# A change to a kernel

A Trainium2 kernel in Tile for eight cores. Each change is traced through the code before it is run; then its result is given, and at the end why.

## The reference

~~~python
import numpy as np
import jax
import jax.numpy as jnp
def _softmax(x, axis=-1):
    return jax.nn.softmax(x, axis=axis)
def _gelu(x):
    return jax.nn.gelu(x, approximate=True)
def _silu(x):
    return jax.nn.silu(x)
def _sigmoid(x):
    return jax.nn.sigmoid(x)
def _layernorm(x, axis=-1, eps=1e-05):
    m = jnp.mean(x, axis=axis, keepdims=True)
    v = jnp.var(x, axis=axis, keepdims=True)
    return (x - m) / jnp.sqrt(v + eps)
def _scatter_add(tgt, idx, src, axis=0):
    return tgt.at[idx].add(src)
def _segment_sum(src, seg, n):
    return jax.ops.segment_sum(src, seg, n)
kernel_name = 'mk_cond_resid_d1_seqx_r2_324d77'
def setup_float32(seed: int=0):
    np.random.seed(seed)
    _w = jnp.asarray
    def _rec_inputs():
        import jax
        import jax.numpy as jnp
        _rk = jax.random.key(0)
        x = 7.22e-05 + 1 * jax.random.normal(jax.random.fold_in(_rk, 1), (16, 512, 1024), jnp.float32)
        _lenS = 512 - jax.random.randint(jax.random.fold_in(_rk, 7), (16,), 0, max(1, 512 // 4) + 1, jnp.int32)
        _lenS2 = 512 - jax.random.randint(jax.random.fold_in(_rk, 8), (16,), 0, max(1, 512 // 4) + 1, jnp.int32)
        cond_2048 = jax.random.bernoulli(jax.random.fold_in(_rk, 11), 0.5063, (16, 1024)).astype(jnp.float32)
        return (x, cond_2048)
    x, cond_2048 = _rec_inputs()
    def _L0_cond_setup():
        import jax, jax.numpy as jnp
        import numpy as np
        NH = 8
        NEG = -1e+30
        key = jax.random.key(0)
        k1, k2, k3, k4 = jax.random.split(key, 4)
        B, D, T = (4, 512, 1024)
        x = jax.random.normal(k1, (B, D, T), dtype=jnp.float32)
        mask = jax.random.randint(k2, (B, T), 0, 2).astype(jnp.float32)
        lim = float(np.sqrt(6.0 / (D + D)))
        Wq = jax.random.uniform(k3, (D, D), dtype=jnp.float32, minval=-lim, maxval=lim)
        Wo = jax.random.uniform(k4, (D, D), dtype=jnp.float32, minval=-lim, maxval=lim)
        return {'x': x, 'mask': mask, 'Wq': Wq, 'Wo': Wo}
    _L0_cond_all = _L0_cond_setup()
    _L0_cond_in = {k: v for k, v in _L0_cond_all.items() if k in ('Wq', 'Wo')}
    del _L0_cond_all
    return {'x': x, 'cond_2048': cond_2048, 'L0_cond_Wq': _L0_cond_in['Wq'], 'L0_cond_Wo': _L0_cond_in['Wo']}
def reference_float32(x, cond_2048, L0_cond_Wq, L0_cond_Wo):
    import jax
    import jax.numpy as jnp
    def _L0_cond_ref(x, mask, Wq, Wo):
        import jax, jax.numpy as jnp
        import numpy as np
        NH = 8
        NEG = -1e+30
        B, D, T = x.shape
        dk = D // NH
        scale = 1.0 / jnp.sqrt(jnp.asarray(dk, x.dtype))
        xt = jnp.transpose(x, (0, 2, 1))
        q = xt @ Wq.T
        qh = q.reshape(B, T, NH, dk).transpose(0, 2, 1, 3)
        scores = scale * jnp.einsum('bhqd,bhkd->bhqk', qh, qh)
        cmask = mask[:, None, None, :]
        rmask = mask[:, None, :, None]
        logits = (scores * cmask + (1.0 - cmask) * NEG) * rmask
        attn = jax.nn.softmax(logits, axis=-1)
        ctx = jnp.einsum('bhqk,bhkd->bhqd', attn, qh)
        ctx = ctx.transpose(0, 2, 1, 3).reshape(B, T, D)
        out = ctx @ Wo.T
        return jnp.transpose(out, (0, 2, 1))
    x = x + _L0_cond_ref(x, cond_2048, L0_cond_Wq, L0_cond_Wo)
    return x
_drawn_inputs = setup_float32
def setup_float32(seed=0):
    import zlib
    import numpy as np
    out = dict(_drawn_inputs(seed))
    spreads = {}
    factors = {}
    for name, (base, spread) in spreads.items():
        noise = np.random.default_rng([zlib.crc32(name.encode()), seed]).standard_normal(out[name].shape)
        drawn = base * np.exp(spread * noise) if base else spread * noise
        out[name] = jnp.asarray(drawn.astype(out[name].dtype))
    for name, factor in factors.items():
        out[name] = (out[name] * factor).astype(out[name].dtype)
    return out
def setup_inputs():
    return {k: jnp.asarray(v).astype(jnp.bfloat16) for k, v in setup_float32(0).items()}
def reference(**inputs):
    out = reference_float32(**{k: v.astype(jnp.float32) for k, v in inputs.items()})
    return jax.tree.map(lambda v: v.astype(jnp.bfloat16), out)
~~~

## The kernel

This version passes the check below.

~~~python
import numpy as np
from concourse import mybir
from concourse.libnrt import get_dma_mask_from_physical, logical_to_physical_core_id
BF = mybir.dt.bfloat16
F16 = mybir.dt.float16
F32 = mybir.dt.float32
I32 = mybir.dt.int32
U16 = mybir.dt.uint16
U32 = mybir.dt.uint32
AF = mybir.ActivationFunctionType
ALU = mybir.AluOpType
AX = mybir.AxisListType
ET = mybir.EngineType
NB = 2
H = 8
DK = 64
D = 512
T = 1024
NS = 576
NSG = 641
MCOL = NSG
UCOL = 0
SCALE = 0.125
QC = [[(0, 128), (128, 192), (320, 256)], [(0, 192), (192, 256), (448, 128)]]
TC = [[(0, 192), (192, 336), (528, 496)], [(0, 304), (304, 464), (768, 256)]]
TG = [[192, 336, 498], [306, 468, 258]]
NSW = 128
def input_shard_spec():
    return {
        "x": (("core_a", "core_b", "hbm"), None, None),
        "cond_2048": (("core_a", "core_b", "hbm"), None),
    }
def _consts():
    p = np.arange(128)
    cols = {}
    parts = []
    at = 0
    def put(name, a):
        nonlocal at
        a = np.asarray(a, dtype=np.float32)
        cols[name] = (at, at + a.shape[1])
        parts.append(a)
        at += a.shape[1]
    put("ident", np.eye(128))
    put("upper", (p[:, None] < p[None, :]))
    put("half", np.stack([np.broadcast_to(((p % 16) // 8 == h)[None, :], (128, 128)) for h in range(2)], 1).reshape(128, 256))
    put("sel", np.stack([(p[:, None] == 2 * np.arange(64)[None, :] + h) for h in range(2)], 1).reshape(128, 128))
    put("iota16", np.broadcast_to(np.arange(16)[None], (128, 16)))
    ic = np.concatenate([np.arange(36), np.arange(32, 36), [0]])
    put("iotac", np.broadcast_to(ic[None], (128, 41)))
    put("tval", p[:, None] * 8 + np.arange(8)[None])
    put("slot", np.stack([p, 128 + p, 256 + p, 384 + p, 512 + p % 64], 1))
    return np.concatenate(parts, 1).astype(np.float16), cols
def kernel(tc, ins, outs):
    nc = tc.nc
    out = outs[0]
    x_in, m_in, wq_in, wo_in = ins["x"], ins["cond_2048"], ins["L0_cond_Wq"], ins["L0_cond_Wo"]
    carr, cc_cols = _consts()
    ctab = nc.inline_tensor(carr)
    from contextlib import ExitStack
    es = ExitStack()
    with es:
        recvp = es.enter_context(tc.sbuf_pool(name="recv", bufs=1))
        cp = es.enter_context(tc.sbuf_pool(name="const", bufs=1))
        wp = es.enter_context(tc.sbuf_pool(name="work", bufs=1))
        xp = es.enter_context(tc.sbuf_pool(name="xi", bufs=5))
        bp = es.enter_context(tc.sbuf_pool(name="batch", bufs=2))
        pp = es.enter_context(tc.sbuf_pool(name="probs", bufs=4))
        ps_s = es.enter_context(tc.psum_pool(name="ps_s", bufs=2))
        ps_v = es.enter_context(tc.psum_pool(name="ps_v", bufs=2))
        ps_m = es.enter_context(tc.psum_pool(name="ps_m", bufs=2))
        NCH = NB * 6
        recv = [recvp.tile([128, 7, 2 * TC[k // 6][k // 2 % 3][1]], BF, name=f"recv{k}") for k in range(NCH - 4)]
        for k, old in ((8, 4), (9, 5), (10, 2), (11, 3)):
            recv.append(recv[old][:, :, 0:2 * TC[1][k // 2 % 3][1]])
        mk = cp.tile([128, NB, 8], BF, name="mk")
        ct = cp.tile([128, carr.shape[1]], F16, name="ct")
        xs = [wp.tile([128, 4, T], BF, name=f"x{b}") for b in range(NB)]
        wq = xp.tile([128, 4, D], BF, name="wq", tag="xi")
        wo = xp.tile([128, 4, D], BF, name="wo", tag="xi")
        with tc.manual_schedule(engines={ET.SP}):
            nc.sync.dma_start(out=mk[:], in_=m_in.rearrange("b (p j) -> p b j", j=8))
            nc.sync.dma_start(out=ct[:], in_=ctab[:, :])
            for pr in range(2):
                nc.sync.dma_start(out=xs[0][:, 2 * pr:2 * pr + 2], in_=x_in[0, 256 * pr:256 * (pr + 1), :].rearrange("(a p) t -> p a t", p=128))
                nc.sync.dma_start(out=wq[:, :, 256 * pr:256 * pr + 256], in_=wq_in.rearrange("(a p) i -> p a i", p=128)[:, :, 256 * pr:256 * pr + 256])
            for pr in range(2):
                nc.sync.dma_start(out=xs[1][:, 2 * pr:2 * pr + 2], in_=x_in[1, 256 * pr:256 * (pr + 1), :].rearrange("(a p) t -> p a t", p=128))
            nc.sync.dma_start(out=wo[:], in_=wo_in.rearrange("(a p) i -> p a i", p=128))
        def cst(name, lo=0, hi=None):
            a, b = cc_cols[name]
            return ct[:, a + lo:(b if hi is None else a + hi)]
        junk = cp.tile([128, 128], BF, name="junk")
        nc.vector.memset(junk[:].bitcast(U32), 0)
        one8 = cp.tile([128, 8], F32, name="one8")
        nc.vector.memset(one8[:], 1.0)
        onem = cp.tile([128, 128], F16, name="onem")
        nc.vector.memset(onem[:], 1.0)
        ident = cp.tile([128, 128], BF, name="ident")
        wqT = cp.tile([128, 4, D], BF, name="wqT")
        woT = cp.tile([128, 4, D], BF, name="woT")
        V = [wp.tile([128, 5, 4, 130], BF, name=f"V{b}") for b in range(NB)]
        qT = [wp.tile([128, 4, NS], BF, name=f"qT{b}") for b in range(NB)]
        oc = [wp.tile([128, 2, NS + 1, 2], BF, name=f"oc{b}") for b in range(NB)]
        def clear_pads(b):
            nc.gpsimd.memset(V[b][:, 4].rearrange("p a b -> p (a b)").bitcast(U32), 0)
        def warm(n):
            for _ in range(n):
                wt = ps_v.tile([128, 512], F32, name="wt", tag="pv")
                nc.tensor.matmul(wt[:], lhsT=junk[:, 0:128], rhs=junk[:].unsqueeze(1).to_broadcast([128, 4, 128]), start=True, stop=True)
        cs = cp.tile([128, NB, 8], F16, name="cs")
        rowtot = cp.tile([128, NB], F16, name="rowtot")
        offs = cp.tile([128, 2, NB], F32, name="offs")
        vi = cp.tile([128, NB, 8], I32, name="vi")
        ab = cp.tile([128, 2, NB, 8], I32, name="ab")
        abf = cp.tile([128, 2, NB, 8], F16, name="abf")
        tm = cp.tile([128, NB, 8], F16, name="tm")
        gidx = [cp.tile([128, 41], U16, name=f"gidx{b}") for b in range(NB)]
        uidx = [[cp.tile([128, -(-TG[b][c] // 16)], U16, name=f"uidx{b}_{c}") for c in range(3)] for b in range(NB)]
        valid = cp.tile([128, NB, 5], F32, name="valid")
        vm = cp.tile([128, NB, 8], F16, name="vm")
        def number_slots():
            for b in range(NB):
                nc.vector.tensor_tensor_scan(out=cs[:, b], data0=one8[:], data1=mk[:, b], initial=0.0, op0=ALU.mult, op1=ALU.add)
            nc.vector.tensor_copy(out=rowtot[:], in_=cs[:, :, 7])
            off = ps_m.tile([128, 2, NB], F32, name="off", tag="m")
            nc.tensor.matmul(off[:, 0], lhsT=cst("upper"), rhs=rowtot[:], start=True, stop=True)
            nc.tensor.matmul(off[:, 1], lhsT=onem[:], rhs=rowtot[:], start=True, stop=True)
            nc.vector.tensor_tensor(out=tm[:], in0=mk[:], in1=cst("tval").unsqueeze(1).to_broadcast([128, NB, 8]), op=ALU.mult)
            nc.vector.tensor_copy(out=ident[:], in_=cst("ident"))
            nc.vector.tensor_copy(out=offs[:], in_=off[:])
            nc.vector.scalar_tensor_tensor(out=vi[:], in0=cs[:], scalar=-1.0, in1=offs[:, 0].unsqueeze(2).to_broadcast([128, NB, 8]), op0=ALU.add, op1=ALU.add)
            nc.vector.tensor_scalar(out=ab[:, 0], in0=vi[:], scalar1=4, scalar2=None, op0=ALU.arith_shift_right)
            nc.vector.tensor_scalar(out=ab[:, 1], in0=vi[:], scalar1=15, scalar2=None, op0=ALU.bitwise_and)
            nc.vector.tensor_copy(out=abf[:], in_=ab[:])
        bmr = [cp.tile([128, 8, 8, 16], F16, name=f"bmr{b}") for b in range(NB)]
        am = [cp.tile([128, 8, 41], F16, name=f"am{b}") for b in range(NB)]
        um = [cp.tile([128, 2, 128], F16, name=f"um{b}") for b in range(NB)]
        def gather_digits(b):
            bm = cp.tile([128, 8, 16], F16, name=f"bm{b}")
            nc.vector.tensor_tensor(out=bm[:], in0=cst("iota16").unsqueeze(1).to_broadcast([128, 8, 16]), in1=abf[:, 1, b].unsqueeze(2).to_broadcast([128, 8, 16]), op=ALU.is_equal)
            nc.vector.tensor_tensor(out=am[b][:], in0=cst("iotac").unsqueeze(1).to_broadcast([128, 8, 41]), in1=abf[:, 0, b].unsqueeze(2).to_broadcast([128, 8, 41]), op=ALU.is_equal)
            nc.vector.tensor_tensor(out=bm[:], in0=bm[:], in1=tm[:, b].unsqueeze(2).to_broadcast([128, 8, 16]), op=ALU.mult)
            nc.vector.tensor_copy(out=bmr[b][:], in_=bm[:].unsqueeze(2).to_broadcast([128, 8, 8, 16]))
        def gather_index_sum(b, gp):
            for j in range(8):
                nc.tensor.matmul(gp, lhsT=bmr[b][:, j].rearrange("p a c -> p (a c)"), rhs=am[b][:, j], start=j == 0, stop=j == 7)
        def output_digits(b):
            nc.vector.scalar_tensor_tensor(out=vm[:, b], in0=vi[:, b], scalar=1.0, in1=mk[:, b], op0=ALU.add, op1=ALU.mult)
            for h in range(2):
                nc.vector.tensor_tensor(out=um[b][:, h].rearrange("p (a j) -> p a j", j=8), in0=vm[:, b].unsqueeze(1).to_broadcast([128, 16, 8]), in1=cst("half", 128 * h, 128 * h + 128).rearrange("p (a j) -> p a j", j=8), op=ALU.mult)
        def gather_index_store(b, gp):
            nc.vector.tensor_copy(out=gidx[b][:], in_=gp)
        def output_index_sum(b, up):
            for h in range(2):
                nc.tensor.matmul(up, lhsT=um[b][:, h], rhs=cst("sel", 64 * h, 64 * h + 64), start=h == 0, stop=h == 1)
        def output_index_store(b, up):
            for c in range(3):
                w = uidx[b][c].shape[1]
                lo = TC[b][c][0] // 16
                top = float(QC[b][c][0] + QC[b][c][1])
                m = min(w, 64 - lo)
                if m < w:
                    nc.vector.memset(uidx[b][c][:], 0)
                nc.vector.tensor_scalar_min(out=uidx[b][c][:, 0:m], in0=up[:, lo:lo + m], scalar1=top)
        def transpose_weight(src, dst, its, acts):
            for it in its:
                tp = ps_m.tile([128, D], BF, name="tp", tag="m")
                for ot in range(4):
                    nc.tensor.transpose(tp[:, 128 * ot:128 * (ot + 1)], src[:, ot, 128 * it:128 * (it + 1)], ident[:])
                if it in acts:
                    nc.scalar.copy(out=dst[:, it], in_=tp[:])
                else:
                    nc.vector.tensor_copy(out=dst[:, it], in_=tp[:])
        xc = [None] * NB
        xsum = [cp.tile([128, 4], F32, name=f"xsum{b}") for b in range(NB)]
        xi = {}
        def interleave(b, dt, act):
            pr, e = dt // 2, dt % 2
            if e == 0:
                xi[b, pr] = xp.tile([128, T, 2], BF, name="xi", tag="xi")
            if act:
                nc.scalar.activation(out=xi[b, pr][:, :, e], in_=xs[b][:, dt], func=AF.Copy, accum_out=xsum[b][:, dt:dt + 1])
            else:
                nc.vector.tensor_scalar(out=xi[b, pr][:, :, e], in0=xs[b][:, dt], scalar1=1.0, scalar2=None, op0=ALU.mult, op1=ALU.add, accum_out=xsum[b][:, dt:dt + 1])
        def gather_x_slot(b):
            xc[b] = bp.tile([128, 2, NSG + 1, 2], BF, name="xc")
        def gather_x(b, pr):
            nc.gpsimd.indirect_copy(
                out=xc[b][:, pr, 0:NSG, :].bitcast(U32).rearrange("p a b -> p (a b)"),
                data=xi[b, pr][:].bitcast(U32).rearrange("p a b -> p (a b)"),
                idxs=gidx[b][:, 0:41], i_know_this_is_slow=True)
        def mark_valid(b):
            nc.vector.tensor_scalar(out=valid[:, b], in0=cst("slot"), scalar1=offs[:, 1, b:b + 1], scalar2=None, op0=ALU.is_lt)
        def valid_columns(b):
            nc.gpsimd.tensor_copy(out=V[b][:, 0:4, :, 0:130:129], in_=valid[:, b, 0:4].unsqueeze(2).unsqueeze(3).to_broadcast([128, 4, 4, 2]))
            for e in range(2):
                r = slice(64 * e, 64 * e + 64)
                nc.gpsimd.tensor_copy(out=V[b][r, 4, :, 129 * e:129 * e + 1], in_=valid[r, b, 4:5].unsqueeze(1).to_broadcast([64, 4, 1]))
        def vproj(b, vp, st, dts):
            for dt in dts:
                nc.tensor.matmul(vp, lhsT=xc[b][:, dt // 2, 128 * st:128 * (st + 1), dt % 2], rhs=wqT[:, dt], start=dt == 0, stop=dt == 3)
        def vstore(b, vp, st, act):
            v3 = vp.rearrange("p (h d) -> p h d", h=4)
            vld = valid[:, b, st:st + 1]
            if st < 4:
                if act:
                    nc.scalar.activation(out=V[b][:, st, :, 1:129], in_=v3, func=AF.Copy, scale=vld)
                else:
                    nc.vector.tensor_scalar(out=V[b][:, st, :, 1:129], in0=v3, scalar1=vld, scalar2=None, op0=ALU.mult)
            else:
                for e in range(2):
                    r = slice(64 * e, 64 * e + 64)
                    nc.vector.tensor_scalar(out=V[b][r, st, :, 1 + 64 * e:65 + 64 * e], in0=v3[r, :, 64 * e:64 * e + 64], scalar1=vld[r], scalar2=None, op0=ALU.mult)
        def transpose_q(b, hp, act):
            tp = (ps_v if act and hp < 2 else ps_m).tile([128, 640], BF, name="tq", tag="pv" if act and hp < 2 else "m")
            for st in range(5):
                nc.tensor.transpose(tp[:, 128 * st:128 * (st + 1)], V[b][:, st, hp, 1:129], ident[:])
            if act and hp % 2 == 0:
                nc.scalar.copy(out=qT[b][:, hp, 0:512], in_=tp[:, 0:512])
            else:
                nc.vector.tensor_copy(out=qT[b][:, hp, 0:512], in_=tp[:, 0:512])
            nc.vector.tensor_copy(out=qT[b][0:64, hp, 512:576], in_=tp[0:64, 512:576])
            nc.vector.tensor_copy(out=qT[b][64:128, hp, 512:576], in_=tp[64:128, 576:640])
        def mean_column(b):
            for pr in range(2):
                nc.vector.tensor_scalar_mul(out=xc[b][:, pr, MCOL, :], in0=xsum[b][:, 2 * pr:2 * pr + 2], scalar1=1.0 / T)
        def uniform_sum(b, qm):
            for mt in range(4):
                for dt in range(4):
                    nc.tensor.matmul(qm[:, mt:mt + 1], lhsT=wqT[:, dt, 128 * mt:128 * (mt + 1)], rhs=xc[b][:, dt // 2, MCOL, dt % 2:dt % 2 + 1], start=dt == 0, stop=dt == 3)
        def uniform_rows(b, qm):
            qms = bp.tile([128, 4], BF, name="qms")
            nc.vector.tensor_copy(out=qms[:], in_=qm)
            return qms
        def uniform_out(b, qms):
            om = ps_m.tile([128, 8], F32, name="om", tag="m")
            for mt in range(4):
                for hp in range(4):
                    nc.tensor.matmul(om[:, mt:mt + 1], lhsT=woT[:, hp, 128 * mt:128 * (mt + 1)], rhs=qms[:, hp:hp + 1], start=hp == 0, stop=hp == 3)
            nc.vector.tensor_copy(out=oc[b][:, :, UCOL, :], in_=om[:, 0:4].rearrange("p (a e) -> p a e", e=2))
        class Chunk:
            def __init__(s, b, c):
                s.b, s.c = b, c
                s.q0, s.qn = QC[b][c]
                s.nt = -(-s.qn // 128)
                s.at = [ti * (s.qn - 128) for ti in range(s.nt)]
                s.kpt = min(4, 512 // s.qn)
                s.P = {}
                s.g = {}
                s.ctxT = None
            def units(s):
                u = [(s, hp, k0) for hp in range(4) for k0 in range(0, 4, s.kpt)]
                u.insert(2 if (s.b, s.c) == (0, 0) else 0, (s, -1, 0))
                return u
        def fill(u):
            s, hp, k0 = u
            b, q0, qn = s.b, s.q0, s.qn
            sp = ps_s.tile([128, 2, 512], F32, name="s", tag="s")
            if hp < 0:
                for h, e in ((0, 0), (2, 1), (1, 0), (3, 1), (2, 0), (0, 1), (3, 0), (1, 1)):
                    r = slice(64 * e, 64 * e + 64)
                    nc.tensor.matmul(sp[r, h // 2, (h % 2) * qn:(h % 2 + 1) * qn], lhsT=qT[b][r, h, 512:576], rhs=qT[b][r, h, q0:q0 + qn], start=True, stop=True)
                P = pp.tile([128, 4, qn], BF, name="P4", bufs=2)
                nc.scalar.activation(out=P[:].rearrange("p (a b) q -> p a (b q)", a=2), in_=sp[:, :, 0:2 * qn], func=AF.Exp, scale=SCALE)
                s.P4 = P
            else:
                for kt in range(s.kpt):
                    for e in range(2):
                        r = slice(64 * e, 64 * e + 64)
                        nc.tensor.matmul(sp[:, e, kt * qn:(kt + 1) * qn], lhsT=qT[b][r, hp, 128 * (k0 + kt):128 * (k0 + kt + 1)], rhs=qT[b][r, hp, q0:q0 + qn], start=True, stop=True)
                P = pp.tile([128, 2, s.kpt, qn], BF, name="P", tag="P")
                nc.scalar.activation(out=P[:].rearrange("p e k q -> p e (k q)"), in_=sp[:, :, 0:s.kpt * qn], func=AF.Exp, scale=SCALE)
                s.P[hp, k0] = P
        def pv(s, hp):
            b = s.b
            o2 = ps_v.tile([128, 2, 130], F32, name="pv", tag="pv")
            s.cn = getattr(s, "cn", {})
            cn = s.cn[hp] = bp.tile([128, 2, 2, DK], BF, name="cn")
            rc = bp.tile([128, 2, 2], F32, name="rc")
            nt, w = s.nt, 128
            for ti in range(nt):
                o = s.at[ti]
                for e in range(2):
                    for kt in range(5):
                        src = s.P[hp, kt // s.kpt * s.kpt][:, e, kt % s.kpt, o:o + w] if kt < 4 else s.P4[:, hp, o:o + w]
                        nc.tensor.matmul(o2[0:w, ti, 65 * e:65 * e + 65], lhsT=src, rhs=V[b][:, kt, hp, 65 * e:65 * e + 65], start=kt == 0, stop=kt == 4)
            nc.vector.reciprocal(rc[0:w, 0:nt], o2[0:w, 0:nt, 0:130:129])
            nc.vector.tensor_tensor(out=cn[0:w, 0:nt], in0=o2[0:w, 0:nt, 1:129].rearrange("p t (e d) -> p t e d", e=2), in1=rc[0:w, 0:nt].unsqueeze(3).to_broadcast([w, nt, 2, DK]), op=ALU.mult)
        def tail(s, hp):
            if s.ctxT is None:
                s.ctxT = bp.tile([128, 4, s.qn], BF, name="ctxT", tag=f"ctxT")
            tp = ps_m.tile([128, s.qn], BF, name="tc", tag="m")
            for ti in range(s.nt):
                nc.tensor.transpose(tp[:, s.at[ti]:s.at[ti] + 128], s.cn[hp][:, ti].rearrange("p e d -> p (e d)"), ident[:])
            nc.vector.tensor_copy(out=s.ctxT[:, hp], in_=tp[:])
        def wo_proj(s, pr):
            b, c, q0, qn = s.b, s.c, s.q0, s.qn
            t0, tw = TC[b][c]
            op = ps_m.tile([128, 2, qn], F32, name="op", tag="m")
            for e in range(2):
                for hp in range(4):
                    nc.tensor.matmul(op[:, e], lhsT=woT[:, hp, 256 * pr + 128 * e:256 * pr + 128 * e + 128], rhs=s.ctxT[:, hp], start=hp == 0, stop=hp == 3)
            nc.vector.tensor_copy(out=oc[b][:, pr, 1 + q0:1 + q0 + qn, :].rearrange("p q e -> p e q"), in_=op[:])
            g = bp.tile([128, TG[b][c], 2], BF, name=f"g{b}{c}", tag="g", bufs=2)
            nc.gpsimd.indirect_copy(
                out=g[:].bitcast(U32).rearrange("p a b -> p (a b)"),
                data=oc[b][:, pr, 0:1 + q0 + qn].bitcast(U32).rearrange("p a b -> p (a b)"),
                idxs=uidx[b][c][:], i_know_this_is_slow=True)
            s.g[pr] = g
        def finish(s, pr):
            b, c = s.b, s.c
            t0, tw = TC[b][c]
            y = bp.tile([128, 2, tw], BF, name=f"y{b}{c}", tag="y", bufs=3)
            nc.vector.tensor_tensor(out=y[:], in0=xs[b][:, 2 * pr:2 * pr + 2, t0:t0 + tw], in1=s.g[pr][:, 0:tw, :].rearrange("p t e -> p e t"), op=ALU.add)
            ship((s.b * 3 + s.c) * 2 + pr, s.b, s.c, pr, y)
        def out_view(core, b, c, pr):
            t0, tw = TC[b][c]
            return out[core * NB + b].rearrange("(a p) t -> p a t", p=128)[:, 2 * pr:2 * pr + 2, t0:t0 + tw]
        link = [None, None]
        links = es.enter_context(ExitStack())
        def open_link(n, ks):
            links.close()
            link[0] = links.enter_context(tc.collective(replica_groups=[list(range(8))], shared_outs=[recv[k][:] for k in ks], sems=len(ks), stream=f"s{n}"))
            link[1] = ks[0]
        def ship(k, b, c, pr, y):
            yf = y[:].rearrange("p a t -> p (a t)")
            if k in (8, 10):
                open_link(k, (k, k + 1))
            cc, sem = link[0], link[0].sems[k - link[1]]
            for arm in tc.SwitchCoreId([ET.Pool, ET.SP], n=NSW):
                me = arm.logical % 8
                root = logical_to_physical_core_id(arm.logical - me, arm.node_id_4)
                if me == 0:
                    cc.wait_entry_barrier(synchronizes=[])
                    tot = 0
                    for r in range(1, 8):
                        ph = logical_to_physical_core_id(arm.logical + r, arm.node_id_4)
                        tot += bin(get_dma_mask_from_physical(ph, root)).count("1")
                    nc.sync.dma_start(out=out_view(0, b, c, pr), in_=y[:])
                    cc.wait_inc(sem, tot, acquire=[recv[k][:]])
                    for r in range(1, 8):
                        nc.sync.dma_start(out=out_view(r, b, c, pr), in_=recv[k][:, r - 1].rearrange("p (a t) -> p a t", a=2))
                else:
                    mask = get_dma_mask_from_physical(int(arm) % 128, root)
                    cc.remote_dma(recv[k][:, me - 1], yf, remote_sem=sem, pid=root % 8, routing_id=arm.pa.rid, dma_engine_mask=mask)
        with tc.manual_schedule(engines={ET.PE, ET.DVE, ET.Activation, ET.Pool}):
            clear_pads(0)
            open_link(0, range(8))
            warm(6)
            number_slots()
            warm(8)
            gather_digits(0)
            gp = ps_m.tile([128, 41], F32, name="gp", tag="m")
            gather_index_sum(0, gp[:])
            gather_index_store(0, gp[:])
            for b in range(NB):
                mark_valid(b)
            interleave(0, 0, True)
            interleave(0, 1, True)
            gather_x_slot(0)
            gather_x(0, 0)
            warm(2)
            transpose_weight(wq, wqT, (0, 1), (1,))
            interleave(0, 2, True)
            interleave(0, 3, False)
            gather_x(0, 1)
            valid_columns(0)
            clear_pads(1)
            valid_columns(1)
            warm(3)
            transpose_weight(wq, wqT, (2, 3), (3,))
            va = [ps_s.tile([128, 2, 512], F32, name="s", tag="s") for _ in range(2)]
            v4 = ps_m.tile([128, D], F32, name="vp", tag="m")
            vps = [va[st // 2][:, st % 2] for st in range(4)] + [v4[:]]
            for st in range(5):
                vproj(0, vps[st], st, (0, 1))
            gather_digits(1)
            for b in range(NB):
                output_digits(b)
            mean_column(0)
            for dt in range(4):
                interleave(1, dt, dt % 2 == 0)
            gather_x_slot(1)
            mean_column(1)
            for st in range(5):
                vproj(0, vps[st], st, (2, 3))
            misc = ps_m.tile([128, 256], F32, name="misc", tag="m")
            gp, ups, qm0 = misc[:, 0:41], [misc[:, 64 + 64 * b:128 + 64 * b] for b in range(NB)], misc[:, 192:196]
            gather_index_sum(1, gp)
            for b in range(NB):
                output_index_sum(b, ups[b])
            uniform_sum(0, qm0)
            for st in range(5):
                vstore(0, vps[st], st, st in (0, 2, 3))
            gather_index_store(1, gp)
            for b in range(NB):
                output_index_store(b, ups[b])
            qms0 = uniform_rows(0, qm0)
            for pr in range(2):
                gather_x(1, pr)
            warm(2)
            chunks = [Chunk(b, c) for b in range(NB) for c in range(3)]
            units = [u for s in chunks for u in s.units()]
            qm = {}
            def vpiece(st):
                vp = ps_m.tile([128, D], F32, name="vp", tag="m")
                vproj(1, vp[:], st, range(4))
                vstore(1, vp[:], st, False)
            extra = {}
            def place(i, f):
                extra.setdefault(i, []).append(f)
            for hp in range(4):
                transpose_q(0, hp, True)
            fill(units[0])
            place(0, lambda: transpose_weight(wo, woT, (0, 1), ()))
            place(1, lambda: transpose_weight(wo, woT, (2, 3), ()))
            place(3, lambda: uniform_out(0, qms0))
            for st in range(5):
                place(6 + 2 * st, lambda st=st: vpiece(st))
            for hp in range(4):
                place(15 + 2 * hp, lambda hp=hp: transpose_q(1, hp, False))
            def uniform1():
                qp = ps_m.tile([128, 8], F32, name="qp", tag="m")
                uniform_sum(1, qp[:, 0:4])
                qm[1] = uniform_rows(1, qp[:, 0:4])
            place(17, uniform1)
            place(21, lambda: uniform_out(1, qm[1]))
            later, after = {}, {}
            done = set()
            for i, (s, hp, k0) in enumerate(units):
                if 0 < i + 1 < len(units):
                    fill(units[i + 1])
                for f in extra.pop(i, []):
                    f()
                for f in after.pop(i, []):
                    f()
                for f in later.pop(i, []):
                    f()
                if hp >= 0 and k0 + s.kpt >= 4:
                    ok = max(i, units.index((s, -1, 0)))
                    after.setdefault(ok + 1, []).append(lambda s=s, h=hp: pv(s, h))
                    later.setdefault(ok + 3, []).append(lambda s=s, h=hp: tail(s, h))
                    if hp == 3:
                        later.setdefault(ok + 4, []).append(lambda s=s: wo_proj(s, 0))
                        later.setdefault(ok + 4, []).append(lambda s=s: wo_proj(s, 1))
                        later.setdefault(ok + 5, []).append(lambda s=s: finish(s, 0))
                        later.setdefault(ok + 6, []).append(lambda s=s: finish(s, 1))
            for i in sorted(after):
                for f in after[i]:
                    f()
            for i in sorted(later):
                for f in later[i]:
                    f()
~~~

## The check

Each version is built for the chip and then run in the instruction-level simulator with its race detector on. The run must end, and the outputs must be finite and agree with the reference within bounds. A version can fail by a data race, a semaphore race, a deadlock, NaN or inf, wrong values, a read of memory that it has not written, or a refusal by the build. The simulator fills memory that was never written with NaN and refuses most reads of bytes that still belong to an earlier tile. Tile gives a tile its slot at its first write; tiles of one tag take their slots in the order in which the code first writes them, while other ready work may be reordered; a deadlock over slots is found when the kernel is built. The race detector takes semaphore waits and drains, with what follows from them, as order. Queue order serves between TensorE's matmuls and transposes, except in the row-tile case below; on another engine it does not order a compute instruction's write after an earlier compute instruction's read, whatever the distance. It also counts as data races, when nothing orders them, two engines on one PSUM bank and 32-partition quadrant, reads included; two matmuls from different row tiles of one tiling mode into one bank and quadrant; and two Pool instructions in which different Q7 cores both read or both write the same 16 partitions, the cores being counted from each operand's start partition. A wait on an engine's compute instruction covers its earlier compute instructions. Most reads of SBUF or PSUM bytes last written under another tensor's name are refused, padding included.

## Change 1, to the kernel above

~~~diff
--- before.py
+++ after.py
@@ -21,9 +21,9 @@
 MCOL = NSG
 UCOL = 0
 SCALE = 0.125
-QC = [[(0, 128), (128, 192), (320, 256)], [(0, 192), (192, 256), (448, 128)]]
-TC = [[(0, 192), (192, 336), (528, 496)], [(0, 304), (304, 464), (768, 256)]]
-TG = [[192, 336, 498], [306, 468, 258]]
+QC = [[(0, 128), (128, 192), (320, 256)], [(0, 192), (192, 192), (384, 192)]]
+TC = [[(0, 192), (192, 336), (528, 496)], [(0, 304), (304, 352), (656, 368)]]
+TG = [[192, 336, 498], [306, 354, 372]]
 NSW = 128
 def input_shard_spec():
     return {
@@ -70,9 +70,15 @@
         ps_v = es.enter_context(tc.psum_pool(name="ps_v", bufs=2))
         ps_m = es.enter_context(tc.psum_pool(name="ps_m", bufs=2))
         NCH = NB * 6
-        recv = [recvp.tile([128, 7, 2 * TC[k // 6][k // 2 % 3][1]], BF, name=f"recv{k}") for k in range(NCH - 4)]
-        for k, old in ((8, 4), (9, 5), (10, 2), (11, 3)):
-            recv.append(recv[old][:, :, 0:2 * TC[1][k // 2 % 3][1]])
+        w0, w1, w2 = (2 * t for _, t in TC[0])
+        early = [recvp.tile([128, 7 * (w0 + w1)], BF, name=f"early{pr}") for pr in range(2)]
+        late = [recvp.tile([128, 7 * w2], BF, name=f"late{pr}") for pr in range(2)]
+        next0 = [recvp.tile([128, 7 * 2 * TC[1][0][1]], BF, name=f"next{pr}") for pr in range(2)]
+        def slots(tile, at, w):
+            return tile[:, 7 * at:7 * (at + w)].rearrange("p (r w) -> p r w", r=7)
+        recv = [slots(early[pr], 0, w0) for pr in range(2)] + [slots(early[pr], w0, w1) for pr in range(2)] + [slots(late[pr], 0, w2) for pr in range(2)]
+        recv += [slots(next0[pr], 0, 2 * TC[1][0][1]) for pr in range(2)]
+        recv += [slots(early[pr], 0, 2 * TC[1][1][1]) for pr in range(2)] + [slots(late[pr], 0, 2 * TC[1][2][1]) for pr in range(2)]
         mk = cp.tile([128, NB, 8], BF, name="mk")
         ct = cp.tile([128, carr.shape[1]], F16, name="ct")
         xs = [wp.tile([128, 4, T], BF, name=f"x{b}") for b in range(NB)]
@@ -213,7 +219,7 @@
                     r = slice(64 * e, 64 * e + 64)
                     nc.vector.tensor_scalar(out=V[b][r, st, :, 1 + 64 * e:65 + 64 * e], in0=v3[r, :, 64 * e:64 * e + 64], scalar1=vld[r], scalar2=None, op0=ALU.mult)
         def transpose_q(b, hp, act):
-            tp = (ps_v if act and hp < 2 else ps_m).tile([128, 640], BF, name="tq", tag="pv" if act and hp < 2 else "m")
+            tp = ps_m.tile([128, 640], BF, name="tq", tag="m")
             for st in range(5):
                 nc.tensor.transpose(tp[:, 128 * st:128 * (st + 1)], V[b][:, st, hp, 1:129], ident[:])
             if act and hp % 2 == 0:
@@ -229,16 +235,9 @@
             for mt in range(4):
                 for dt in range(4):
                     nc.tensor.matmul(qm[:, mt:mt + 1], lhsT=wqT[:, dt, 128 * mt:128 * (mt + 1)], rhs=xc[b][:, dt // 2, MCOL, dt % 2:dt % 2 + 1], start=dt == 0, stop=dt == 3)
-        def uniform_rows(b, qm):
-            qms = bp.tile([128, 4], BF, name="qms")
-            nc.vector.tensor_copy(out=qms[:], in_=qm)
-            return qms
-        def uniform_out(b, qms):
-            om = ps_m.tile([128, 8], F32, name="om", tag="m")
-            for mt in range(4):
-                for hp in range(4):
-                    nc.tensor.matmul(om[:, mt:mt + 1], lhsT=woT[:, hp, 128 * mt:128 * (mt + 1)], rhs=qms[:, hp:hp + 1], start=hp == 0, stop=hp == 3)
-            nc.vector.tensor_copy(out=oc[b][:, :, UCOL, :], in_=om[:, 0:4].rearrange("p (a e) -> p a e", e=2))
+        def uniform_rows(s, qm):
+            s.ctxT = bp.tile([128, 4, s.qn + 1], BF, name="ctxTu", tag="ctxT")
+            nc.vector.tensor_copy(out=s.ctxT[:, :, UCOL], in_=qm)
         class Chunk:
             def __init__(s, b, c):
                 s.b, s.c = b, c
@@ -246,6 +245,7 @@
                 s.nt = -(-s.qn // 128)
                 s.at = [ti * (s.qn - 128) for ti in range(s.nt)]
                 s.kpt = min(4, 512 // s.qn)
+                s.u = 1 if c == 0 else 0
                 s.P = {}
                 s.g = {}
                 s.ctxT = None
@@ -293,15 +293,15 @@
             tp = ps_m.tile([128, s.qn], BF, name="tc", tag="m")
             for ti in range(s.nt):
                 nc.tensor.transpose(tp[:, s.at[ti]:s.at[ti] + 128], s.cn[hp][:, ti].rearrange("p e d -> p (e d)"), ident[:])
-            nc.vector.tensor_copy(out=s.ctxT[:, hp], in_=tp[:])
+            nc.vector.tensor_copy(out=s.ctxT[:, hp, s.u:], in_=tp[:])
         def wo_proj(s, pr):
             b, c, q0, qn = s.b, s.c, s.q0, s.qn
             t0, tw = TC[b][c]
-            op = ps_m.tile([128, 2, qn], F32, name="op", tag="m")
+            op = ps_m.tile([128, 2, qn + s.u], F32, name="op", tag="m")
             for e in range(2):
                 for hp in range(4):
                     nc.tensor.matmul(op[:, e], lhsT=woT[:, hp, 256 * pr + 128 * e:256 * pr + 128 * e + 128], rhs=s.ctxT[:, hp], start=hp == 0, stop=hp == 3)
-            nc.vector.tensor_copy(out=oc[b][:, pr, 1 + q0:1 + q0 + qn, :].rearrange("p q e -> p e q"), in_=op[:])
+            nc.vector.tensor_copy(out=oc[b][:, pr, 1 + q0 - s.u:1 + q0 + qn, :].rearrange("p q e -> p e q"), in_=op[:])
             g = bp.tile([128, TG[b][c], 2], BF, name=f"g{b}{c}", tag="g", bufs=2)
             nc.gpsimd.indirect_copy(
                 out=g[:].bitcast(U32).rearrange("p a b -> p (a b)"),
@@ -321,12 +321,10 @@
         links = es.enter_context(ExitStack())
         def open_link(n, ks):
             links.close()
-            link[0] = links.enter_context(tc.collective(replica_groups=[list(range(8))], shared_outs=[recv[k][:] for k in ks], sems=len(ks), stream=f"s{n}"))
+            link[0] = links.enter_context(tc.collective(replica_groups=[list(range(8))], shared_outs=[recv[k] for k in ks], sems=len(ks), stream=f"s{n}"))
             link[1] = ks[0]
         def ship(k, b, c, pr, y):
             yf = y[:].rearrange("p a t -> p (a t)")
-            if k in (8, 10):
-                open_link(k, (k, k + 1))
             cc, sem = link[0], link[0].sems[k - link[1]]
             for arm in tc.SwitchCoreId([ET.Pool, ET.SP], n=NSW):
                 me = arm.logical % 8
@@ -338,7 +336,7 @@
                         ph = logical_to_physical_core_id(arm.logical + r, arm.node_id_4)
                         tot += bin(get_dma_mask_from_physical(ph, root)).count("1")
                     nc.sync.dma_start(out=out_view(0, b, c, pr), in_=y[:])
-                    cc.wait_inc(sem, tot, acquire=[recv[k][:]])
+                    cc.wait_inc(sem, tot, acquire=[recv[k]])
                     for r in range(1, 8):
                         nc.sync.dma_start(out=out_view(r, b, c, pr), in_=recv[k][:, r - 1].rearrange("p (a t) -> p a t", a=2))
                 else:
@@ -354,78 +352,87 @@
             gp = ps_m.tile([128, 41], F32, name="gp", tag="m")
             gather_index_sum(0, gp[:])
             gather_index_store(0, gp[:])
-            for b in range(NB):
-                mark_valid(b)
             interleave(0, 0, True)
             interleave(0, 1, True)
             gather_x_slot(0)
             gather_x(0, 0)
-            warm(2)
             transpose_weight(wq, wqT, (0, 1), (1,))
             interleave(0, 2, True)
             interleave(0, 3, False)
             gather_x(0, 1)
-            valid_columns(0)
+            for b in range(NB):
+                mark_valid(b)
+                valid_columns(b)
             clear_pads(1)
-            valid_columns(1)
-            warm(3)
-            transpose_weight(wq, wqT, (2, 3), (3,))
+            warm(5)
+            chunks = [Chunk(b, c) for b in range(NB) for c in range(3)]
+            units = [u for s in chunks for u in s.units()]
             va = [ps_s.tile([128, 2, 512], F32, name="s", tag="s") for _ in range(2)]
+            vps = [va[st // 2][:, st % 2] for st in range(4)]
+            vproj(0, vps[0], 0, (0, 1))
+            transpose_weight(wq, wqT, (2,), (2,))
+            vproj(0, vps[1], 1, (0, 1))
+            transpose_weight(wq, wqT, (3,), ())
+            gather_digits(1)
             v4 = ps_m.tile([128, D], F32, name="vp", tag="m")
-            vps = [va[st // 2][:, st % 2] for st in range(4)] + [v4[:]]
-            for st in range(5):
+            vps.append(v4[:])
+            for st in range(2, 5):
                 vproj(0, vps[st], st, (0, 1))
-            gather_digits(1)
+            misc = ps_m.tile([128, 256], F32, name="misc", tag="m")
+            gp, ups, qmp = misc[:, 0:41], [misc[:, 64 + 64 * b:128 + 64 * b] for b in range(NB)], misc[:, 192:196]
+            gather_index_sum(1, gp)
+            interleave(1, 0, True)
+            interleave(1, 1, False)
+            gather_index_store(1, gp)
+            mean_column(0)
+            gather_x_slot(1)
+            gather_x(1, 0)
+            interleave(1, 2, True)
+            interleave(1, 3, False)
+            gather_x(1, 1)
             for b in range(NB):
                 output_digits(b)
-            mean_column(0)
-            for dt in range(4):
-                interleave(1, dt, dt % 2 == 0)
-            gather_x_slot(1)
-            mean_column(1)
             for st in range(5):
                 vproj(0, vps[st], st, (2, 3))
-            misc = ps_m.tile([128, 256], F32, name="misc", tag="m")
-            gp, ups, qm0 = misc[:, 0:41], [misc[:, 64 + 64 * b:128 + 64 * b] for b in range(NB)], misc[:, 192:196]
-            gather_index_sum(1, gp)
             for b in range(NB):
                 output_index_sum(b, ups[b])
-            uniform_sum(0, qm0)
+            uniform_sum(0, qmp)
             for st in range(5):
                 vstore(0, vps[st], st, st in (0, 2, 3))
-            gather_index_store(1, gp)
+            vq = [ps_v.tile([128, 512], F32, name="vq", tag="pv") for _ in range(2)]
+            for st in range(2):
+                vproj(1, vq[st][:], st, (0, 1))
             for b in range(NB):
                 output_index_store(b, ups[b])
-            qms0 = uniform_rows(0, qm0)
-            for pr in range(2):
-                gather_x(1, pr)
-            warm(2)
-            chunks = [Chunk(b, c) for b in range(NB) for c in range(3)]
-            units = [u for s in chunks for u in s.units()]
-            qm = {}
-            def vpiece(st):
-                vp = ps_m.tile([128, D], F32, name="vp", tag="m")
-                vproj(1, vp[:], st, range(4))
-                vstore(1, vp[:], st, False)
+            uniform_rows(chunks[0], qmp)
             extra = {}
             def place(i, f):
                 extra.setdefault(i, []).append(f)
             for hp in range(4):
                 transpose_q(0, hp, True)
+                if hp == 1:
+                    for st in range(2):
+                        vproj(1, vq[st][:], st, (2, 3))
+            for st in range(2):
+                vstore(1, vq[st][:], st, False)
             fill(units[0])
-            place(0, lambda: transpose_weight(wo, woT, (0, 1), ()))
-            place(1, lambda: transpose_weight(wo, woT, (2, 3), ()))
-            place(3, lambda: uniform_out(0, qms0))
-            for st in range(5):
-                place(6 + 2 * st, lambda st=st: vpiece(st))
-            for hp in range(4):
-                place(15 + 2 * hp, lambda hp=hp: transpose_q(1, hp, False))
+            def vpiece(st):
+                vp = ps_m.tile([128, D], F32, name="vp", tag="m")
+                vproj(1, vp[:], st, range(4))
+                vstore(1, vp[:], st, False)
             def uniform1():
                 qp = ps_m.tile([128, 8], F32, name="qp", tag="m")
+                mean_column(1)
                 uniform_sum(1, qp[:, 0:4])
-                qm[1] = uniform_rows(1, qp[:, 0:4])
-            place(17, uniform1)
-            place(21, lambda: uniform_out(1, qm[1]))
+                uniform_rows(chunks[3], qp[:, 0:4])
+            place(0, lambda: transpose_weight(wo, woT, (0, 1), ()))
+            place(1, lambda: vpiece(2))
+            place(2, lambda: transpose_weight(wo, woT, (2, 3), ()))
+            place(3, lambda: vpiece(3))
+            place(10, lambda: vpiece(4))
+            for hp in range(4):
+                place(12 + 2 * hp, lambda hp=hp: transpose_q(1, hp, False))
+            place(20, uniform1)
             later, after = {}, {}
             done = set()
             for i, (s, hp, k0) in enumerate(units):
@@ -446,6 +453,8 @@
                         later.setdefault(ok + 4, []).append(lambda s=s: wo_proj(s, 1))
                         later.setdefault(ok + 5, []).append(lambda s=s: finish(s, 0))
                         later.setdefault(ok + 6, []).append(lambda s=s: finish(s, 1))
+                        if s.b == 1 and s.c < 2:
+                            later.setdefault(ok + 7, []).append(lambda k=8 + 2 * s.c: open_link(k, (k, k + 1)))
             for i in sorted(after):
                 for f in after[i]:
                     f()
~~~

### Trace

1. The diff, in order.
 - `QC`/`TC`/`TG`: batch 1 becomes queries 192/192/192, tokens 304/352/368, gathers 306/354/372.
 - recv: `early`, `late` and `next0` tiles, with `slots` views replacing per-k tiles.
 - `transpose_q`: always PSUM tag "m".
 - `uniform_rows`/`uniform_out`: the uniform row becomes column 0 of chunk 0's `ctxT`, with `s.u` in `tail` and `wo_proj`.
 - `open_link` moves out of `ship` to `ok + 7`; recv operands lose `[:]`.
 - Prologue: `mark_valid`, `valid_columns`, `clear_pads(1)`, warms, weight transposes, interleaves and gathers are reordered; `vq` takes tag "pv".
 - Unit placements of `vpiece`, `transpose_q(1)` and `uniform1` move.

2. Tables. Batch 1 token starts 304 and 656 are multiples of 16, giving lo = 19 and 41. Widths are ceil(354/16)=23 and ceil(372/16)=24. For c=2, m = min(24, 64-41) = 23, so the memset branch runs, and 23*16 = 368 covers `tw`. The clip `top` is 384 for c=1; a half-density mask has about 332 ones by token 656, with deviation about 13, so 384 leaves four deviations. Query chunks 0, 192, 384 end at 576. For qn=192, `kpt` is 2 and `at` is [0, 64]; two 192-column score blocks use 384 of 512 columns in a bank. This closes.

3. recv bytes. `early` is 7*(384+672)*2 = 14784 bytes, equal to the old 5376+9408; `late` is 13888 and `next0` 8512, as before. recv[8] needs 704 <= 1056 columns per sender, recv[10] needs 736 <= 992. There is no growth and no overrun.

4. Does reuse of `early` overwrite unread data? recv[8] covers elements 0..4927 of `early[0]`, over recv[0] (0..2687) and part of recv[2] (2688..7391). The new collective names recv[8] in `shared_outs`, on the same tile whose earlier views `nc.sync.dma_start(... in_=recv[k][:, r - 1]...)` read. It opens after `finish(s, 1)` of chunk (1,0), k=7, and before k=8 ships. k=10 opens after k=9 likewise. The call order is sound; the inside of `tc.collective` is not printed, so a small doubt over its barrier remains.

5. Units: (0,0) takes 0..4, (0,1) 5..13, (0,2) 14..22, (1,0) 23..31, (1,1) 32..40, (1,2) 41..49. Could tag "ctxT" (2 slots) deadlock? Chunk 0 is first written in `uniform_rows` and last read at 4+4=8. Chunk 1 is first written at 7+3=10 and read at 17. Chunk 2 is first written at 16+3=19. Chunk 3 is first written by `uniform1` at 20, taking the slot chunk 1 left at 17. Chunk 2 is last read at 26 and chunk 4 starts at 37. No cycle.

6. Uniform column. `uniform_rows` fills `s.ctxT[:, :, UCOL]`, `tail` fills `s.u:`, so all qn+1 columns exist before `wo_proj`. `op` is at most 2*256*4 = 2048 bytes; with u=1 the largest is 2*193*4 = 1544, one bank. Each e group ends before the next `start=True`, which is what the Trainium skill's PSUM page requires of groups sharing a bank and quadrant. The copy lands at `1 + q0 - s.u` = 0 for c=0, per pr, before that pr's gather. `woT` is complete by unit 2 while the first `wo_proj` is at 8. Closed.

7. PSUM slots. Tag "m" runs tp(0), tp(1), tp(2), tp(3), `v4`, `misc`. `transpose_q(0, 0)` needs `v4` freed by `vstore(0, .., 4)`, and hp=1 needs `misc` freed by `uniform_rows(chunks[0])`; both come earlier in VectorE order and depend only on earlier work. `vq` takes both "pv" slots after the warms, and is released by `vstore(1, ..)` before the first `pv` at unit 1 or later. The split accumulation groups (`va`, `v4`, `vq`) each own a whole bank, so no foreign `start=True` clears their bits. No deadlock.

8. Tag "xi" (5 slots): wq, wo, xi[0,0], xi[0,1], xi[1,0]; the sixth, xi[1,1], needs a release. `gather_x(0, 0)` is finished with xi[0,0], and wq's last transpose precedes `interleave(1, 2, True)` in code. `gidx[1]` is stored before `gather_x(1, 0)`. `mean_column(1)` now follows the gathers and precedes `uniform_sum(1)`. Closed.

9. Valid columns. `clear_pads(b)` is `nc.gpsimd.memset(V[b][:, 4]..., 0)`: all 4*130 columns of key tile 4, including columns 0 and 129. `valid_columns(b)` writes `V[b][r, 4, :, 129 * e:129 * e + 1]` with `valid[r, b, 4:5]`. The old order was `clear_pads(1)`, then `valid_columns(1)`. The new order is `for b in range(NB): mark_valid(b); valid_columns(b)`, then `clear_pads(1)`. For b=0, `clear_pads(0)` ran at the very start, so V[0] is right. For b=1 the memset comes after the ones. Does the scheduler swap them? Both are on Pool inside `tc.manual_schedule(... ET.Pool)` and overlap in one tile, so the write-after-write dependency keeps code order; it is ordered, not a race.

10. Is the ones column rewritten later? `vstore(1, .., 4)` writes `1 + 64 * e:65 + 64 * e`, columns 1..128 only. `transpose_q` reads 1:129. Nothing writes 0 or 129 of V[1][:, 4] again, so they stay 0. The memory is written, so this is no unwritten read.

11. Consequence in `pv`: for kt=4, `rhs=V[b][:, kt, hp, 65 * e:65 * e + 65]` supplies values for slots 512..575 but zero to the denominator column (0 for e=0, 129 for e=1). `reciprocal` takes the sum over slots 0..511 alone: positive and finite, so no NaN.

12. Does data reach slots 512 and up? Each mask row has 1024 draws at 0.5063: mean 518, deviation 16. Eight cores each have one batch-1 row, so some hold more than 512 kept tokens almost surely. With Wq variance (6/1024)/3, q has unit variance over 512 inputs; the self score is about 0.125*64 = 8, exp about 2981, against roughly 518*1.65 = 855 from the other keys. A query in slot 512+ loses its own dominant term from the denominator, making its attention output about 4.5 times too large. Its value is near 1, so errors of about 3 appear in whole output columns; the other queries shift by a smaller amount.

13. Rest. `mark_valid` only needs the constants in `ct` and `offs`, written in `number_slots`. `vpiece(4)` at unit 10 precedes `transpose_q(1, 0)` at 12; the last transpose, at 18, precedes batch 1's first fill at iteration 22. These close.

14. Weighing. The certain fault is step 9: ones columns of batch 1's last key tile erased on every schedule, giving finite wrong rows for batches with more than 512 kept tokens. The only competitor is the unseen barrier behaviour of step 4, which no printed line makes faulty. The forecast is wrong values.

Verdict before the run: it gives wrong values (chance of passing: 4 in 100).

### Result

The version gave wrong values.

~~~text
AssertionError: relative error 1.780539e+00 > 2e-2
assert 1.7805385525313357 < 0.02
~~~

## Trying a fix

Step 9 already found this fault. The relative error 1.780539e+00 against 2e-2 is finite, as step 11 expects from a denominator that misses slots 512..575 of batch 1. The line at fault is `clear_pads(1)` placed after `valid_columns(1)`; the memset has to come first, as `clear_pads(0)` already does.

~~~diff
--- before.py
+++ after.py
@@ -361,8 +361,8 @@
             interleave(0, 3, False)
             gather_x(0, 1)
+            clear_pads(1)
             for b in range(NB):
                 mark_valid(b)
                 valid_columns(b)
-            clear_pads(1)
             warm(5)
             chunks = [Chunk(b, c) for b in range(NB) for c in range(3)]
~~~

With the memset of `V[1][:, 4]` before the loop, the ones in columns 0 and 129 survive and the denominator covers all slots. Both writes stay on Pool with the same overlap, so their order is tracked as before, and no tile or slot changes. The remaining risk is a fault that the wrong values hid, such as the reuse of `early` and `late` or the tighter clip at 384; both looked sound. Chance of passing: 88 in 100.

The patched version passed the check.

The pass confirms that the misplaced `clear_pads(1)` was the fault, and the patch cures it (not run on a chip). It gives up only the late place of the clear: `valid_columns(0)` now stands behind that memset in Pool's code order, though batch 0 does not need it. The rest of the change stays, and the code shows no other place to mend. The reuse of `early` and `late` and the clip at 384 passed only as part of the whole.

## Why change 1 failed

The rule comes from the code: the later of two writes to the same bytes stays, and Tile keeps such a pair in order, so no race is reported. Before the change the order `clear_pads(1)`, `valid_columns(1)` protected the ones columns of `V[1][:, 4]`. A chip would compute the same wrong denominator, since the order is fixed in the program (not run).

The trace in hindsight. The forecast was right, by the real cause. Steps 9 to 11 decided it, and they hold.

Step 12's sizes are estimates from the input distribution and its count of kept tokens is statistical; the message confirms a large error but not which columns carry it. Step 4 rested on the unprinted inside of `tc.collective`. The patched version keeps the moved `open_link` and the shared `early` and `late` buffers and passes, which settles that doubt for the check, though not for a chip. The same pass bears out what steps 5 to 8 conclude on slots and the uniform column.

To carry over. When a reordering moves a whole-region clear past a helper that fills a few columns of that region, list every later writer of those columns; if none follows, the clear erases them without any race or unwritten read.
